# A change to a kernel

A Trainium2 kernel in raw Bass. Each change is traced through the code before it is run; then its result is given, and at the end why.

## The inputs

The reference program's inputs, by name, type and shape:

~~~text
L0_attn_x: float32 [8, 512, 256]
L0_attn_Wq: float32 [256, 256]
L0_attn_bq: float32 [256]
L0_attn_Wk: float32 [256, 256]
L0_attn_bk: float32 [256]
L0_attn_Wv: float32 [256, 256]
L0_attn_bv: float32 [256]
L0_attn_Wo: float32 [256, 256]
L0_attn_bo: float32 [256]
L0_ffn_w_gate: int32 [768, 256]
L0_ffn_w_up: int32 [768, 256]
L0_ffn_w_down: int32 [256, 768]
L1_attn_Wq: float32 [1024, 256]
L1_attn_Wk: float32 [1024, 256]
L1_attn_Wv: float32 [1024, 256]
L1_attn_Wo: float32 [256, 1024]
L1_ffn_W_r: float32 [256, 256]
L1_ffn_W_k: float32 [256, 256]
L1_ffn_W_v: float32 [256, 256]
L1_ffn_mu_r: float32 [256]
L1_ffn_mu_k: float32 [256]
~~~

## The kernel

This version passes the check below. Parts that the changes do not touch are left out, as marked.

~~~python
import numpy as np
import concourse.bass as bass
from concourse import mybir
from contextlib import ExitStack
F32 = mybir.dt.float32
F32R = mybir.dt.float32r
I32 = mybir.dt.int32
BF16 = mybir.dt.bfloat16
ALU = mybir.AluOpType
ACT = mybir.ActivationFunctionType
BATCH, T, D = 8, 512, 256
P = 128
NT = T // P
NC = D // P
# ... lines 15 to 19 left out
HID = 768
NM = HID // P
# ... lines 22 to 24 left out
NP1 = H1 // 2
# ... lines 26 to 28 left out
UNITS = 5
MASKED = -1.0e30
class Signal:
    def __init__(self, sem, per, before=0):
        self.sem, self.per, self.before = sem, per, before
    def at(self, i, n):
        return i * self.per + n + self.before
class Ring:
    def __init__(self, banks, full, free, before=0):
        self.banks, self.full, self.free = banks, full, free
        full.before, free.before = before, before + len(banks)
    def bank(self, n):
        return self.banks[n % len(self.banks)]
    def claim(self, i, n):
        return self.free.at(i, n - len(self.banks) + 1)
    def arrived(self, i, n):
        return self.full.at(i, n + 1)
# ... lines 46 to 55 left out
def uses(names):
    return {name: n for n, name in enumerate(names)}
def hold(nc, holder, ones):
    nc.gpsimd.tensor_tensor(holder, ones[:, 0:1], ones[:, 1:2], ALU.mult)
def mask_pair(pool, nc, probs, done):
    for part in (probs[:, :, 0:P], probs[:, 1:4:2, 384:512], probs[:, 4:5, 256:384]):
        n = part.shape[1]
        nc.gpsimd.affine_select(out=part, in_=part, compare_op=ALU.is_ge, fill=0.0, base=0,
                                pattern=[[0, n], [1, P]], channel_multiplier=-1).then_inc(done.sem, 1)
def program(nc, a):
    x_mid = nc.dram_tensor("x_mid", (BATCH, T, D), F32, kind="Internal").ap()
    tok = lambda ap, i: ap[i].rearrange("(t p) d -> p t d", p=P)
    with ExitStack() as ctx:
        psum = ctx.enter_context(nc.psum_tensor("psum", [P, 8, BANK], F32))
        banks = [psum[:, b, :] for b in range(8)]
        ident = ctx.enter_context(nc.sbuf_tensor("ident", [P, P], F32))
        expo = ctx.enter_context(nc.sbuf_tensor("expo", [P, NT], F32))
        with ExitStack() as memory:
            tail = phase1(nc, ctx, memory, a, x_mid, tok, banks, ident, expo)
        with ExitStack() as memory:
            phase2(nc, ctx, memory, a, x_mid, tok, banks, ident, expo, tail)
class Weights:
# ... lines 78 to 92 left out
    def low(self, dve, n):
        dve.wait_ge(self.high_done, n + 1)
        self.nc.vector.tensor_tensor(self.plan[n][2], self.raw(n), self.plan[n][1].bitcast(F32),
                                     ALU.subtract).then_inc(self.low_done, 1)
class Norm:
# ... lines 98 to 123 left out
    def apply(self, out, src, t):
        return self.nc.vector.tensor_scalar(out, src, self.mv[:, t, 0:1], self.rstd[:, t:t + 1],
                                            ALU.subtract, ALU.mult)
def product(nc, out, terms, chunks):
    todo = [(l, r, c) for c in range(chunks) for l, r in terms]
    for k, (l, r, c) in enumerate(todo):
        last = nc.tensor.matmul(out, l(c), r(c), start=(k == 0), stop=(k == len(todo) - 1))
    return last
def token_major(nc, out, x, w, t, cols, chunks):
    return product(nc, out, [(lambda c, p=p: p[:, c, t * P:(t + 1) * P], lambda c, q=q: q[:, c, cols])
                             for p, q in split_terms(*x, *w)], chunks)
def width_major(nc, out, x, w, cols, chunks):
    return product(nc, out, [(lambda c, q=q: q[:, c, cols], lambda c, p=p: p[:, c, :])
                             for p, q in split_terms(*x, *w)], chunks)
def phase1(nc, ctx, memory, a, x_mid, tok, banks, ident, expo):
# ... lines 139 to 144 left out
    def sig(name, per):
        return Signal(sem(name), per)
# ... lines 147 to 167 left out
    att = sbr("att", [P, NT, D])
# ... lines 169 to 174 left out
    dve_holder = sb("dve_holder", [P, len(banks)])
    act_holder = sb("act_holder", [P, len(banks)])
# ... lines 177 to 188 left out
    xT = [sb("xT" + s, [P, NC, T], F32R) for s in ("_hi", "_lo")]
    sb("probs_rest", [P, PSLOTS * UNITS * BANK - (4 + 4 * NT) * D - 2 * NC * T])
    front = [("qk", 0), ("qk", 1), ("bias", 0), ("v", 0), ("bias", 1), ("att_T", 0), ("att_T", 1), ("rope", 0), ("parts", 0),
             ("qk", 2), ("bias", 2), ("rope", 1), ("qk", 3), ("parts", 1), ("v", 1), ("bias", 3), ("rope", 2), ("o", 0),
             ("rope", 3), ("o", 1), ("stack", 0), ("parts", 2), ("stack", 1), ("parts", 3), ("o_stats",), ("stack", 2),
             ("o_norm",), ("stack", 3), ("x1_stats",)]
    fill = [[] for _ in range(H0)]
    fill[0] = [("v_bias", 0), ("x1_norm",)]
    fill[1] = [("x1_T", 0), ("x1_T", 1), ("v_bias", 1)]
    for m in range(NM):
        fill[2 * m + 2] += [("gate", m)]
        fill[2 * m + 3] += [("gated", m), ("up", m)]
        fill[2 * m + 4] += [("hidden", m)]
        fill[min(2 * m + 5, H0 - 1)] += [("hidden_parts", m)]
    heads = []
    for step in range(4):
        for j in range(4):
# ... lines 206 to 209 left out
            heads += fill[4 * step + j]
            heads += [("pv", step - 2)] if j == 1 and step >= 2 else []
            heads += [("outT", step - 2)] if j == 3 and step >= 2 else []
            heads += scores[3:5]
    last = [[("score", p, u) for u in range(UNITS)] for p in (6, 7)]
    heads += [("maxT", 3), ("x_stats",), ("down", 0), ("pv", 2), ("x_norm",)]
    heads += last[0][0:3] + [("down", 1), ("outT", 2)] + last[0][3:5] + last[1][0:3] + [("down", 2)] + last[1][3:5]
    heads += [("down", 3), ("x2_stats",), ("pv", 3), ("outT", 3)]
# ... lines 218 to 220 left out
    order = front + heads + [("x_T", t) for t in range(NT)] + [("x2_norm",), ("loaded",)]
    ffn = {"att_T", "o", "o_stats", "o_norm", "x1_stats", "x1_norm", "x1_T", "gate", "up", "gated", "hidden", "hidden_parts", "down", "x2_stats", "x2_norm"}
    first = {"x_stats", "x_norm", "x_T"}
    loading = {"load", "loaded"}
    attention = {name for name, *_ in order} - ffn - first - loading
    def run(pieces, stages):
        for name, *k in order:
# ... lines 228 to 230 left out
    def program(eng, pieces):
        run(pieces, [(first, 0)])
        run(pieces, [(first, 1), (attention, 0), (loading, 0)])
        with eng.Fori(1, BATCH - 1) as i:
            run(pieces, [(first, i + 1), (attention, i), (ffn, i - 1)])
        run(pieces, [(attention, BATCH - 1), (ffn, BATCH - 2)])
        tail_pieces[eng.engine] = pieces
    tail_pieces = {}
    d_names, s_names, e_names = [], [], []
    for name, *k in order:
        if name in ("x_T", "pv", "outT"):
# ... lines 242 to 254 left out
    du, su, eu = uses(d_names), uses(s_names), uses(e_names)
    ring_d = Ring(banks[0:3], sig("d_full", len(du)), sig("d_free", len(du)), before=NT)
    ring_s = Ring(banks[3:6], sig("s_full", len(su)), sig("s_free", len(su)))
    ring_e = Ring(banks[6:8], sig("e_full", len(eu)), sig("e_free", len(eu)))
    max_tiles = (((0, 0), (1, P)), ((2, 0),), ((3, 0),))
    assert all(len(u) % len(r.banks) == 0 for u, r in ((du, ring_d), (su, ring_s), (eu, ring_e)))
# ... lines 261 to 292 left out
    for c in range(NC):
        for g in range(2):
            cols = slice(g * HID, (g + 1) * HID)
            plan.append((a["wgu"][c * P:(c + 1) * P, cols], wgu[0][:, c, cols], wgu[1][:, c, cols], True))
    for m in range(NM):
        plan.append((a["wd"][m * P:(m + 1) * P, :], wd[0][:, m, :], wd[1][:, m, :], True))
    weights = Weights(nc, sem, plan, staging)
    block = memory.enter_context(nc.Block())
    @block.sync
    def _(sp):
        sp.dma_start(xin[:], tok(a["x"], 0)).then_inc(x_loaded.sem, 16)
        for n in range(len(plan)):
            weights.load(sp, n)
# ... lines 306 to 312 left out
        def next_x(i):
            sp.wait_ge(ring_d.full.sem, ring_d.arrived(i - 1, du["x_T", NT - 1]))
# ... lines 315 to 325 left out
        with sp.Fori(1, BATCH - 1) as i:
# ... lines 327 to 330 left out
        maxima(BATCH - 1)
        store(BATCH - 2)
        residual(BATCH - 1)
        tail_pieces[sp.engine] = {"store": lambda: store(BATCH - 1),
                                  "stored": lambda: sp.wait_ge(x_stored.sem, x_stored.at(BATCH, 0))}
    @block.gpsimd
    def _(pool):
# ... lines 338 to 345 left out
        for eye in (ident, identb):
            nc.gpsimd.affine_select(out=eye[:], in_=eye[:], compare_op=ALU.not_equal, fill=1.0, base=0,
                                    pattern=[[-1, P]], channel_multiplier=1).then_inc(consts, 1)
        nc.gpsimd.affine_select(out=causal[:], in_=causal[:], compare_op=ALU.is_ge, fill=MASKED, base=0,
# ... lines 350 to 353 left out
        def bias(i, t):
# ... lines 355 to 359 left out
            for e in range(2):
                s = sin[:, t, 8 * e:8 * e + 8].unsqueeze(1).broadcast_to([P, 2 * H0, 8])
                nc.gpsimd.tensor_tensor(r[:, :, e, :], x[:, :, 1 - e, :], s, ALU.mult).then_inc(rot_ready.sem, 1)
        def parts(i, t):
            pool.wait_ge(stack_hi.sem, stack_hi.at(i, 2 * t + 2))
            for k, (stack, lo) in enumerate(((stackq, 1), (stackk, 2))):
                st = stack[:, t % 2, :].rearrange("p (h r) -> p h r", r=ROW0)
                full = rop[:, t, k * D:(k + 1) * D].rearrange("p (h r) -> p h r", r=HD0)
                nc.gpsimd.tensor_tensor(st[:, :, lo * HD0:(lo + 1) * HD0], full,
                                        st[:, :, 0:HD0].bitcast(F32), ALU.subtract).then_inc(stack_ready.sem, 1)
# ... lines 370 to 374 left out
        def hidden(i, m):
            pool.wait_ge(hid_hi.sem, hid_hi.at(i, m + 1))
            nc.gpsimd.tensor_tensor(hT[1][:, m, :], hid[:, m % 2, :], hT[0][:, m, :].bitcast(F32),
                                    ALU.subtract).then_inc(hid_split.sem, 1)
# ... lines 379 to 382 left out
        program(pool, {
            "x_stats": lambda i: norm_x.gpsimd(pool, i, 0), "bias": bias, "parts": parts, "score": score,
            "o_stats": lambda i: norm_f.gpsimd(pool, i, 0), "x1_stats": lambda i: norm_f.gpsimd(pool, i, 1),
            "hidden_parts": hidden, "x2_stats": lambda i: norm_f.gpsimd(pool, i, 2), "x2_norm": x2})
        tail_pieces[pool.engine]["hidden_done"] = lambda: pool.wait_ge(hid_split.sem, hid_split.at(BATCH, 0))
    @block.scalar
    def _(act):
# ... lines 390 to 393 left out
        for n in range(NC):
            weights.high(act, n)
        act.wait_ge(consts, 11)
        nc.scalar.activation(identr[:], ident[:], ACT.Copy).then_inc(identr_ready, 1)
        for b in range(len(ring_s.banks)):
            nc.scalar.activation(act_holder[:, b:b + 1], expo[:, 0:1], ACT.Copy).then_inc(ring_s.free.sem, 1)
        def x_T(i, t):
            n = du["x_T", t]
            act.wait_ge(ring_d.full.sem, ring_d.arrived(i - 1, n))
            nc.scalar.activation(xT[0][:, :, t * P:(t + 1) * P],
# ... lines 404 to 437 left out
        def score(i, p, u):
            if u == 0 and p >= PSLOTS:
                act.wait_ge(ring_d.full.sem, ring_d.arrived(i, du["pv", (p - PSLOTS) // 2]))
# ... lines 441 to 460 left out
        program(act, {"load": lambda i, n: weights.high(act, n), "x_T": x_T, "qk": qk, "v": v, "parts": parts, "stack": stack, "maxT": row_max, "score": score,
                      "att_T": y_T("att_T"), "x1_T": y_T("x1_T"), "gate": gate, "hidden_parts": hidden_high})
    @block.vector
    def _(dve):
        for n in range(NC):
            weights.low(dve, n)
        dve.wait_ge(c_loaded, 64)
        dve.wait_ge(consts, 11)
        for b in range(len(ring_d.banks)):
            nc.vector.memset(dve_holder[:, b:b + 1], 0.0).then_inc(ring_d.free.sem, 1)
        for b in range(len(ring_d.banks), len(ring_d.banks) + len(ring_e.banks)):
            nc.vector.memset(dve_holder[:, b:b + 1], 0.0).then_inc(ring_e.free.sem, 1)
        def x_stats(i):
            dve.wait_ge(x_loaded.sem, x_loaded.at(i, 16))
            norm_x.statistics(dve, i, 0, lambda t: xin[:, t, :], EPS)
        def x_norm(i):
# ... lines 477 to 479 left out
        def x_T(i, t):
            n = du["x_T", t]
            dve.wait_ge(xT_hi.sem, xT_hi.at(i, t + 1))
            cols = slice(t * P, (t + 1) * P)
            nc.vector.tensor_tensor(xT[1][:, :, cols], ring_d.bank(n)[:, 0:NC * P].rearrange("p (c q) -> p c q", c=NC),
                                    xT[0][:, :, cols].bitcast(F32), ALU.subtract).then_inc(ring_d.free.sem, 1)
        def bias(i, t):
# ... lines 487 to 490 left out
            nc.vector.tensor_tensor(rop[:, t, :].rearrange("p (h r) -> p h r", r=HD0),
                                    qkb[:, t, :].rearrange("p (h r) -> p h r", r=HD0),
                                    c16, ALU.mult).then_inc(rope_cos.sem, 1)
        def v_bias(i, b):
            dve.wait_ge(ring_s.free.sem, ring_s.free.at(i, su["v", b] + 1))
            values = v0[:, 2 * b:2 * b + 2, :, 0:HD0]
            bias_v = b_qkv[:, 2 * D:3 * D].rearrange("p (h r) -> p h r", r=HD0)
            nc.vector.tensor_tensor(values, values, bias_v.unsqueeze(1).broadcast_to([P, 2, H0, HD0]),
# ... lines 499 to 503 left out
        def row_max(i, h):
            for b, tiles in enumerate(max_tiles):
                n = du["max", h, b]
# ... lines 507 to 510 left out
        def pv(i, g):
            n = du["pv", g]
            dve.wait_ge(ring_d.full.sem, ring_d.arrived(i, n))
            nc.vector.tensor_copy(outT[:], ring_d.bank(n)).then_inc(ring_d.free.sem, 1)
        def out_T(i, g):
            n = du["outT", g]
# ... lines 517 to 520 left out
            dst = att[:, :, 64 * g:64 * g + 64].rearrange("p t (j r) -> p t j r", r=HD0)
            nc.vector.tensor_tensor(dst, view[:, :, :, 0:HD0], rden[:].unsqueeze(3).broadcast_to([P, NT, 4, HD0]),
                                    ALU.mult).then_inc(ring_d.free.sem, 1)
        def y_T(name):
            def low(i, c):
                n = eu[name, c]
                dve.wait_ge(yT_hi.sem, yT_hi.at(i, (0 if name == "att_T" else NC) + c + 1))
                nc.vector.tensor_tensor(yT[1][:, c, :], ring_e.bank(n), yT[0][:, c, :].bitcast(F32),
                                        ALU.subtract).then_inc(ring_e.free.sem, 1)
            return low
        def o(i, b):
            n = eu["o", b]
            dve.wait_ge(ring_e.full.sem, ring_e.arrived(i, n))
            if b == 0:
                dve.wait_ge(res_loaded.sem, res_loaded.at(i, 16))
            nc.vector.tensor_tensor(xn[:, 2 * b:2 * b + 2, :], ring_e.bank(n).rearrange("p (t d) -> p t d", d=D),
                                    b_o[:].unsqueeze(1).broadcast_to([P, 2, D]), ALU.add).then_inc(ring_e.free.sem, 1)
        def o_stats(i):
            dve.wait_ge(ring_e.free.sem, ring_e.free.at(i, eu["o", 1] + 1))
            norm_f.statistics(dve, i, 0, lambda t: xn[:, t, :], EPS)
        def o_norm(i):
# ... lines 542 to 553 left out
        def gate(i, m):
            dve.wait_ge(th_ready.sem, th_ready.at(i, m + 1))
            nc.vector.scalar_tensor_tensor(out=gated[:, m % 2, :], in0=gated[:, m % 2, :], scalar=1.0,
                                           in1=ring_e.bank(eu["gate", m]), op0=ALU.add,
                                           op1=ALU.mult).then_inc(ring_e.free.sem, 1)
        def hidden(i, m):
# ... lines 560 to 564 left out
            nc.vector.tensor_tensor(hid[:, m % 2, :], ring_e.bank(n), gated[:, m % 2, :], ALU.mult).then_inc(ring_e.free.sem, 1)
# ... lines 566 to 574 left out
        program(dve, {
            "load": lambda i, n: weights.low(dve, n), "x_stats": x_stats, "x_norm": x_norm, "x_T": x_T, "bias": bias, "v_bias": v_bias, "rope": rope, "max": row_max, "pv": pv,
            "outT": out_T, "att_T": y_T("att_T"), "x1_T": y_T("x1_T"), "o": o, "o_stats": o_stats, "o_norm": o_norm,
# ... lines 578 to 580 left out
    def _(pe):
        pe.wait_ge(consts, 11)
        pe.wait_ge(identr_ready, 1)
        pe.wait_ge(weights.low_done, NC)
        def x_T(i, t):
            n = du["x_T", t]
            pe.wait_ge(ring_d.free.sem, ring_d.claim(i - 1, n))
            pe.wait_ge(xn_ready.sem, xn_ready.at(i, t + 1))
            for c in range(NC):
                last = nc.tensor.transpose(ring_d.bank(n)[:, c * P:(c + 1) * P], xin[:, t, c * P:(c + 1) * P], ident[:])
            last.then_inc(ring_d.full.sem, 1)
        def qk(i, t):
            n = su["qk", t]
            pe.wait_ge(ring_d.free.sem, ring_d.free.at(i - 1, du["x_T", t] + 1))
            pe.wait_ge(ring_s.free.sem, ring_s.claim(i, n))
            token_major(nc, ring_s.bank(n), xT, wqkv, t, slice(0, 2 * D), NC).then_inc(ring_s.full.sem, 1)
        def v(i, b):
            n = su["v", b]
            pe.wait_ge(ring_s.free.sem, ring_s.claim(i, n))
            for t in (2 * b, 2 * b + 1):
                last = token_major(nc, ring_s.bank(n)[:, (t % 2) * D:(t % 2 + 1) * D], xT, wqkv, t, slice(2 * D, 3 * D), NC)
            last.then_inc(ring_s.full.sem, 1)
        def stack(i, t):
            pe.wait_ge(stack_ready.sem, stack_ready.at(i, 2 * t + 2))
            for k, st in (("q", stackq), ("k", stackk)):
                for half in range(2):
                    n = su["stack", t, k, half]
                    pe.wait_ge(ring_s.free.sem, ring_s.claim(i, n))
                    for b in range(4):
                        p = 4 * half + b
                        last = nc.tensor.matmul(ring_s.bank(n)[:, b * P:(b + 1) * P], st[:, t % 2, p * P:(p + 1) * P], identr[:],
                                                start=True, stop=True)
                    last.then_inc(ring_s.full.sem, 1)
        def row_max(i, h):
# ... lines 615 to 617 left out
            for b, tiles in enumerate(max_tiles):
                n = du["max", h, b]
                pe.wait_ge(ring_d.free.sem, ring_d.claim(i, n))
                for t, c0 in tiles:
                    nc.tensor.matmul(ring_d.bank(n)[:, c0:c0 + (t + 1) * P], qT[rows, h // 2, t * P:(t + 1) * P],
                                     kT[rows, h // 2, 0:(t + 1) * P], start=True, stop=False)
                    last = nc.tensor.matmul(ring_d.bank(n)[:, c0 + t * P:c0 + (t + 1) * P], identb[:], causal[:],
                                            start=False, stop=True)
                last.then_inc(ring_d.full.sem, 1)
        def max_T(i, g):
# ... lines 628 to 630 left out
            pe.wait_ge(ring_d.free.sem, ring_d.free.at(i, du["max", 4 * g + 3, 2] + 1))
            for t in range(NT):
                last = nc.tensor.transpose(ring_s.bank(n)[0:4, t * P:(t + 1) * P], rowmax[:, t, 4 * g:4 * g + 4], ident[:])
            last.then_inc(ring_s.full.sem, 1)
        def score(i, p, u):
# ... lines 636 to 640 left out
            for e in range(2):
                at = 2 * (p // 2) + e
                for kt in range(NT):
                    unit, c0, c1 = unit_cols(e, kt)
                    if unit == u:
                        last = nc.tensor.matmul(ring_s.bank(n)[:, c0:c1], kT[rows, at, kt * P:(kt + 1) * P],
                                                qT[rows, at, kt * P:T], start=True, stop=True)
            last.then_inc(ring_s.full.sem, 1)
        def pv(i, g):
            n = du["pv", g]
            pe.wait_ge(ring_d.free.sem, ring_d.claim(i, n))
            pe.wait_ge(masked.sem, masked.at(i, 3 * (2 * g + 2)))
            for kt in range(NT):
                for j in range(4):
                    h = 4 * g + j
                    u, c0, c1 = unit_cols(j // 2, kt)
                    last = nc.tensor.matmul(ring_d.bank(n)[32 * j:32 * j + 32, kt * P:T], v0[:, kt, h, :],
                                            probs[:, (2 * g + j % 2) % PSLOTS, u, c0:c1], start=(kt == 0),
                                            stop=(kt == NT - 1), tile_position=(0, 32 * j))
            last.then_inc(ring_d.full.sem, 1)
        def out_T(i, g):
            n = du["outT", g]
            pe.wait_ge(ring_d.free.sem, ring_d.claim(i, n))
            pe.wait_ge(ring_d.free.sem, ring_d.free.at(i, du["pv", g] + 1))
            for t in range(NT):
                last = nc.tensor.transpose(ring_d.bank(n)[:, t * P:(t + 1) * P], outT[:, t * P:(t + 1) * P], ident[:])
            last.then_inc(ring_d.full.sem, 1)
        def y_T(name, src):
            def transposes(i, c):
                n = eu[name, c]
                pe.wait_ge(ring_e.free.sem, ring_e.claim(i, n))
                if name == "att_T":
                    pe.wait_ge(ring_d.free.sem, ring_d.free.at(i, du["outT", 3] + 1))
                else:
                    pe.wait_ge(yn_ready.sem, yn_ready.at(i, NT))
                for t in range(NT):
                    last = nc.tensor.transpose(ring_e.bank(n)[:, t * P:(t + 1) * P], src[:, t, c * P:(c + 1) * P], ident[:])
                last.then_inc(ring_e.full.sem, 1)
            return transposes
        def o(i, b):
            n = eu["o", b]
            pe.wait_ge(ring_e.free.sem, ring_e.claim(i, n))
            pe.wait_ge(ring_e.free.sem, ring_e.free.at(i, eu["att_T", NC - 1] + 1))
            for t in (2 * b, 2 * b + 1):
                last = token_major(nc, ring_e.bank(n)[:, (t % 2) * D:(t % 2 + 1) * D], yT, wo, t, slice(0, D), NC)
            last.then_inc(ring_e.full.sem, 1)
        def hidden_half(name, k):
            def products(i, m):
# ... lines 689 to 693 left out
                cols = slice(k * HID + m * P, k * HID + (m + 1) * P)
                width_major(nc, ring_e.bank(n), yT, wgu, cols, NC).then_inc(ring_e.full.sem, 1)
            return products
        def down(i, t):
# ... lines 698 to 702 left out
            last = token_major(nc, ring_e.bank(n)[:, (t % 2) * D:(t % 2 + 1) * D], hT, wd, t, slice(0, D), NM)
            if t % 2:
                last.then_inc(ring_e.full.sem, 1)
        program(pe, {"loaded": lambda i: pe.wait_ge(weights.low_done, len(plan)), "x_T": x_T, "qk": qk, "v": v, "stack": stack, "max": row_max, "maxT": max_T, "score": score, "pv": pv,
                     "outT": out_T, "att_T": y_T("att_T", att), "x1_T": y_T("x1_T", xn), "o": o, "gate": hidden_half("gate", 0),
                     "up": hidden_half("up", 1), "down": down})
    return [piece for piece in order if piece[0] in ffn], tail_pieces
def phase2(nc, ctx, memory, a, x_mid, tok, banks, ident, expo, tail):
# ... lines 711 to 716 left out
    def sig(name, per):
        return Signal(sem(name), per)
# ... lines 719 to 721 left out
    wo = [sb("wo" + s, [P, NP1, D], F32R) for s in ("_hi", "_lo")]
# ... lines 723 to 725 left out
    xT = [sb("xT" + s, [P, NC, T], F32R) for s in ("_hi", "_lo")]
# ... lines 727 to 733 left out
    att = sbr("att", [P, T])
# ... lines 735 to 739 left out
    mix = sbr("mix", [P, 2, T])
    mixk = [sbr("mixk" + s, [P, NC, T], F32R) for s in ("_hi", "_lo")]
    with ExitStack() as shared:
        mixr = [shared.enter_context(nc.sbuf_tensor("l1_mixr" + s, [P, NC, T], F32R, side="right")) for s in ("_hi", "_lo")]
    kact = [sbr("kact" + s, [P, NC, T], F32R) for s in ("_hi", "_lo")]
    sig_r = sbr("sig_r", [P, NT, D])
    relu = dx
    pool_holder = sb("pool_holder", [P, NP1])
    dve_holder = sb("dve_holder", [P, len(banks)])
    act_holder = sb("act_holder", [P, len(banks)])
    norm_x = Norm(nc, sb, sig, expo, "x", 1)
    norm_f = Norm(nc, sb, sig, expo, "f", 3)
# ... lines 752 to 761 stand in the diff
        projected = [("q", step), ("k", step)] if step < NP1 else []
        order += scores[0:2] + projected[0:1] + scores[2:4]
        order += [("att", step - 3)] if step >= 3 else []
        order += [("kact", step - 7)] if step >= 7 else []
        order += [("o", step - 4)] if step >= 4 else []
        order += early.get(step, [])
# ... lines 768 to 776 stand in the diff
        for name, *k in order:
            for names, i in stages:
                if name in names and name in pieces:
                    pieces[name](i, *k)
    tail_order, tail_pieces = tail
    high = lambda *numbers: [("high", n) for n in numbers]
    low = lambda *numbers: [("low", n) for n in numbers]
    between = {("att_T", NC - 1): high(0, 1, 2, 3, 4), ("o_stats",): low(0), ("x1_stats",): low(1), ("x1_T", NC - 1): high(5, 6),
               ("hidden_parts", 0): low(2), ("hidden_parts", 1): low(3) + high(7), ("hidden_parts", 2): low(4) + high(8),
               ("hidden_parts", 3): low(5) + high(9), ("hidden_parts", 4): [("x_stats",)] + high(10),
               ("hidden_parts", 5): [("constants",), ("x_norm",)], ("down", 0): low(6, 7) + [("x_T", t) for t in range(NT)],
               ("down", 1): low(8, 9, 10) + high(11, 12, 13) + low(11, 12, 13) + high(14, 15) + low(14, 15)}
    def program(eng, pieces):
        for name, *k in tail_order:
            if name in tail_pieces[eng.engine]:
                tail_pieces[eng.engine][name](BATCH - 1, *k)
            for added, *k in between.get((name, *k), []):
                if added in pieces:
                    pieces[added](0, *k)
        if "ready" in pieces:
            pieces["ready"]()
        run(pieces, [(first, 1), (attention, 0)])
        with eng.Fori(1, BATCH - 1) as i:
# ... lines 800 to 810 stand in the diff
    x_loaded = sig("x_loaded", 16)
    res_loaded = sig("res_loaded", 16)
    x_stored = sig("x_stored", 16)
    xn_ready = sig("xn_ready", NT)
    xT_hi = sig("xT_hi", NT)
    yn_ready = sig("yn_ready", NT)
    x3_ready = sig("x3_ready", 1)
    x4_ready = sig("x4_ready", 1)
    proj_hi = sig("proj_hi", 4 * NP1)
    k_twice = sig("k_twice", 2 * NP1)
    exped = sig("exped", 2 * NP1)
    masked = sig("masked", 3 * NP1)
    summed = sig("summed", 3 * NP1)
    rden_ready = sig("rden_ready", NP1)
    attT_hi = sig("attT_hi", NP1)
    att_split = sig("att_split", NP1)
# ... lines 827 to 841 left out
    for c in range(NP1):
        plan.append((a["wo1"][c * P:(c + 1) * P, :], wo[0][:, c, :], wo[1][:, c, :], False))
    weights = Weights(nc, sem, plan, staging)
    block = memory.enter_context(nc.Block())
    @block.sync
    def _(sp):
        sp.dma_start(xin[:], tok(x_mid, 0)).then_inc(x_loaded.sem, 16)
        for n in range(len(plan)):
            weights.load(sp, n)
        tail_pieces[sp.engine]["store"]()
        tail_pieces[sp.engine]["stored"]()
        def next_x(i):
            sp.wait_ge(ring_d.full.sem, ring_d.arrived(i - 1, du["x_T", NT - 1]))
# ... lines 855 to 864 left out
        with sp.Fori(1, BATCH - 1) as i:
# ... lines 866 to 868 left out
        store(BATCH - 2)
        residual(BATCH - 1)
        store(BATCH - 1)
        sp.wait_ge(x_stored.sem, x_stored.at(BATCH, 0))
    @block.gpsimd
    def _(pool):
        def score(i, p, u):
            if u == UNITS - 1:
# ... lines 877 to 883 left out
                if p >= 2:
                    pool.wait_ge(ring_d.full.sem, ring_d.arrived(i, du["den", p - 2]))
# ... lines 886 to 891 left out
        def att_low(i, p):
            pool.wait_ge(attT_hi.sem, attT_hi.at(i, p + 1))
            nc.gpsimd.tensor_tensor(attT[1][:, p % 2, :], att[:], attT[0][:, p % 2, :].bitcast(F32),
                                    ALU.subtract).then_inc(att_split.sem, 1)
        def mixed(i, c):
            for k, dst in enumerate((mixr, mixk)):
                pool.wait_ge(mix_hi.sem, mix_hi.at(i, 2 * c + k + 1))
                nc.gpsimd.tensor_tensor(dst[1][:, c, :], mix[:, k, :], dst[0][:, c, :].bitcast(F32),
                                        ALU.subtract).then_inc(mix_split.sem, 1)
        def key(i, c):
            pool.wait_ge(kact_hi.sem, kact_hi.at(i, c + 1))
            nc.gpsimd.tensor_tensor(kact[1][:, c, :], relu[:, c, :], kact[0][:, c, :].bitcast(F32),
                                    ALU.subtract).then_inc(kact_split.sem, 1)
# ... lines 905 to 909 left out
        program(pool, {
            "constants": constants, "x_stats": lambda i: norm_x.gpsimd(pool, i, 0), "score": score, "att": att_low,
            "att_last": lambda i: att_low(i, NP1 - 1),
            "o_stats": lambda i: norm_f.gpsimd(pool, i, 0), "x3_stats": lambda i: norm_f.gpsimd(pool, i, 1),
            "mix": mixed, "kact": key, "x4_stats": lambda i: norm_f.gpsimd(pool, i, 2)})
    @block.scalar
    def _(act):
        act.dma_start(mu[:], a["mu"]).then_inc(c_loaded, 16)
        for b in range(len(ring_s.banks)):
            nc.scalar.activation(act_holder[:, b:b + 1], expo[:, 0:1], ACT.Copy).then_inc(ring_s.free.sem, 1)
        def x_T(i, t):
            n = du["x_T", t]
            act.wait_ge(ring_d.full.sem, ring_d.arrived(i - 1, n))
            nc.scalar.activation(xT[0][:, :, t * P:(t + 1) * P],
# ... lines 924 to 930 left out
        def projected(name, dst):
            def high(i, p):
                n = du[name, p]
# ... lines 934 to 938 left out
        def score(i, p, u):
            if u == 0 and p >= 2:
                act.wait_ge(ring_d.full.sem, ring_d.arrived(i, du["den", p - 2]))
# ... lines 942 to 949 left out
        def att_high(i, p):
            act.wait_ge(ring_d.free.sem, ring_d.free.at(i, du["den", p] + 1))
            nc.scalar.activation(attT[0][:, p % 2, :], att[:], ACT.Copy).then_inc(attT_hi.sem, 1)
        def mixed(i, c):
            for k, dst in enumerate((mixr, mixk)):
                act.wait_ge(mix_ready.sem, mix_ready.at(i, 2 * c + k + 1))
                nc.scalar.activation(dst[0][:, c, :], mix[:, k, :], ACT.Copy).then_inc(mix_hi.sem, 1)
# ... lines 957 to 960 left out
        def key(i, c):
            act.wait_ge(sq_ready.sem, sq_ready.at(i, c + 1))
            nc.scalar.activation(kact[0][:, c, :], relu[:, c, :], ACT.Copy).then_inc(kact_hi.sem, 1)
        program(act, {"high": lambda i, n: weights.high(act, n), "x_T": x_T, "v": v, "q": projected("q", qs), "k": projected("k", ks), "score": score, "att": att_high,
                      "att_last": lambda i: att_high(i, NP1 - 1),
                      "mix": mixed, "r": receptance, "kact": key})
    @block.vector
    def _(dve):
        for b, ring in enumerate((ring_d, ring_d, ring_d, ring_f, ring_o, ring_o)):
            nc.vector.memset(dve_holder[:, b:b + 1], 0.0).then_inc(ring.free.sem, 1)
        def ready():
            dve.wait_ge(c_loaded, 16)
            dve.wait_ge(consts, 3)
        def x_stats(i):
            dve.wait_ge(x_loaded.sem, x_loaded.at(i, 16))
            norm_x.statistics(dve, i, 0, lambda t: xin[:, t, :], EPS)
        def x_norm(i):
            dve.wait_ge(norm_x.rstd_ready.sem, norm_x.rstd_ready.at(i, 1))
            for t in range(NT):
                norm_x.apply(xin[:, t, :], xin[:, t, :], t).then_inc(xn_ready.sem, 1)
        def x_T(i, t):
            n = du["x_T", t]
# ... lines 983 to 989 stand in the diff
            for e in range(2):
                half, other = slice(64 * e, 64 * e + 64), slice(64 - 64 * e, 128 - 64 * e)
                low = nc.vector.tensor_tensor(qs[other, slot, e, :], ring_d.bank(n)[half, :], qs[half, slot, e, :].bitcast(F32),
                                              ALU.subtract)
            low.then_inc(ring_d.free.sem, 1)
        def k(i, p):
            n, slot = du["k", p], p % 2
            halves = [(slice(64 * e, 64 * e + 64), slice(64 - 64 * e, 128 - 64 * e)) for e in range(2)]
            dve.wait_ge(proj_hi.sem, proj_hi.at(i, 4 * p + 4))
            for e, (half, other) in enumerate(halves):
                low = nc.vector.tensor_tensor(kl[half, slot, e, :], ring_d.bank(n)[half, :], ks[half, slot, e, :].bitcast(F32),
                                              ALU.subtract)
            low.then_inc(ring_d.free.sem, 1)
            for e, (half, other) in enumerate(halves):
                nc.vector.tensor_copy(ks[other, slot, e, :], ks[half, slot, e, :].bitcast(F32)).then_inc(k_twice.sem, 1)
        def den(i, p):
            if p >= 1:
                dve.wait_ge(att_split.sem, att_split.at(i, p))
            dve.wait_ge(ring_d.full.sem, ring_d.arrived(i, du["den", p]))
            nc.vector.reciprocal(att[:], ring_d.bank(du["den", p])).then_inc(rden_ready.sem, 1)
            dve.wait_ge(rden_ready.sem, rden_ready.at(i, p + 1))
            nc.vector.tensor_tensor(att[:], att[:], ring_d.bank(du["pv", p]), ALU.mult).then_inc(ring_d.free.sem, 2)
        o_half = lambda t: ring_o.bank(t // 2)[:, (t % 2) * D:(t % 2 + 1) * D]
        def o_stats(i):
            dve.wait_ge(ring_o.full.sem, ring_o.arrived(i, 1))
            norm_f.statistics(dve, i, 0, o_half, EPS)
        def o_norm(i):
            dve.wait_ge(norm_f.rstd_ready.sem, norm_f.rstd_ready.at(i, 1))
            for t in range(NT):
                norm_f.apply(xn[:, t, :], o_half(t), t).then_inc((normed, ring_o.free)[t % 2].sem, 1)
            dve.wait_ge(res_loaded.sem, res_loaded.at(i, 16))
            dve.wait_ge(normed.sem, normed.at(i, NT // 2))
            dve.wait_ge(ring_o.free.sem, ring_o.free.at(i, 2))
            nc.vector.tensor_tensor(x3[:], x3[:], xn[:], ALU.add).then_inc(x3_ready.sem, 1)
        def x3_stats(i):
            dve.wait_ge(x3_ready.sem, x3_ready.at(i, 1))
            norm_f.statistics(dve, i, 1, lambda t: x3[:, t, :], EPS)
        def x3_norm(i):
# ... lines 1028 to 1030 left out
        def x3_T(i, c):
            n = fu["x3_T", c]
            dve.wait_ge(ring_f.full.sem, ring_f.arrived(i, n))
            nc.vector.tensor_copy(xs[:, c, 1:T + 1], ring_f.bank(n)).then_inc(ring_f.free.sem, 1)
        def mixed(i, c):
            dve.wait_ge(ring_f.free.sem, ring_f.free.at(i, fu["x3_T", c] + 1))
            nc.vector.tensor_tensor(dx[:, c, :], xs[:, c, 1:T + 1], xs[:, c, 0:T], ALU.subtract).then_inc(dx_ready.sem, 1)
# ... lines 1038 to 1040 left out
            for k in range(2):
                nc.vector.scalar_tensor_tensor(out=mix[:, k, :], in0=dx[:, c, :], scalar=mu[:, k, c:c + 1],
                                               in1=xs[:, c, 0:T], op0=ALU.mult, op1=ALU.add).then_inc(mix_ready.sem, 1)
# ... lines 1044 to 1048 left out
        def key(i, c):
            n = fu["key", c]
# ... lines 1051 to 1053 left out
            nc.vector.tensor_tensor(relu[:, c, :], relu[:, c, :], relu[:, c, :], ALU.mult).then_inc(sq_ready.sem, 1)
        def out(i, b):
            n = fu["out", b]
            dve.wait_ge(gate_ready.sem, gate_ready.at(i, b + 1))
            dve.wait_ge(ring_f.full.sem, ring_f.arrived(i, n))
            nc.vector.scalar_tensor_tensor(out=xn[:, 2 * b:2 * b + 2, :].rearrange("p t d -> p (t d)"),
                                           in0=sig_r[:, 2 * b:2 * b + 2, :].rearrange("p t d -> p (t d)"), scalar=1.0,
                                           in1=ring_f.bank(n), op0=ALU.add, op1=ALU.mult).then_inc(ring_f.free.sem, 1)
        def x4_stats(i):
            dve.wait_ge(ring_f.free.sem, ring_f.free.at(i, fu["out", 1] + 1))
            norm_f.statistics(dve, i, 2, lambda t: xn[:, t, :], 4 * EPS)
        def x4_norm(i):
            dve.wait_ge(norm_f.rstd_ready.sem, norm_f.rstd_ready.at(i, 3))
            for t in range(NT):
# ... lines 1068 to 1074 stand in the diff
    def _(pe):
        def ready():
            pe.wait_ge(consts, 3)
            pe.wait_ge(weights.low_done, len(plan))
        def x_T(i, t):
            n = du["x_T", t]
            pe.wait_ge(ring_d.free.sem, ring_d.claim(i - 1, n))
# ... lines 1082 to 1088 stand in the diff
                pe.wait_ge(ring_d.free.sem, ring_d.free.at(i - 1, du["x_T", NT - 1] + 1))
            pe.wait_ge(ring_s.free.sem, ring_s.claim(i, n))
            token_major(nc, ring_s.bank(n), xT, wv, t, slice(b * BANK, (b + 1) * BANK), NC).then_inc(ring_s.full.sem, 1)
        def projected(name, w):
            def products(i, p):
                n = du[name, p]
                pe.wait_ge(ring_d.free.sem, ring_d.claim(i, n))
                width_major(nc, ring_d.bank(n), xT, w, slice(p * P, (p + 1) * P), NC).then_inc(ring_d.full.sem, 1)
            return products
        def score(i, p, u):
            slot, n = p % 2, su["score", p, u]
# ... lines 1100 to 1102 left out
            for e in range(2):
                for kt in range(NT):
                    unit, c0, c1 = unit_cols(e, kt)
                    if unit == u:
# ... lines 1107 to 1109 left out
                        last = nc.tensor.matmul(bank, kl[:, slot, e, kt * P:(kt + 1) * P], qs[:, slot, e, kt * P:T],
                                                start=False, stop=True)
            last.then_inc(ring_s.full.sem, 1)
        def pv(i, p):
            n = du["pv", p]
            pe.wait_ge(masked.sem, masked.at(i, 3 * p + 3))
            pe.wait_ge(ring_d.free.sem, ring_d.claim(i, n))
            for kt in range(NT):
                for e in range(2):
                    u, c0, c1 = unit_cols(e, kt)
                    last = nc.tensor.matmul(ring_d.bank(n)[64 * e:64 * e + 64, kt * P:T], v1[:, kt, 2 * p + e, :],
                                            probs[:, p % 2, u, c0:c1], start=(kt == 0), stop=(kt == NT - 1),
                                            tile_position=(0, 64 * e))
            last.then_inc(ring_d.full.sem, 1)
        def den(i, p):
            n = du["den", p]
            pe.wait_ge(summed.sem, summed.at(i, 3 * p + 3))
            pe.wait_ge(ring_d.free.sem, ring_d.claim(i, n))
            for cols in (slice(0, P), slice(P, T)):
                for e in range(2):
                    weights = keysum[:, p % 2, e, :] if cols.start else probs[:, p % 2, unit_cols(e, 0)[0], cols]
                    last = nc.tensor.matmul(ring_d.bank(n)[64 * e:64 * e + 64, cols], ones[:], weights,
                                            start=True, stop=True, tile_position=(0, 64 * e))
            last.then_inc(ring_d.full.sem, 1)
        def o(i, p):
            if p == 0:
                pe.wait_ge(ring_o.free.sem, ring_o.claim(i, 1))
            pe.wait_ge(att_split.sem, att_split.at(i, p + 1))
            for t in range(NT):
                terms = split_terms(*attT, *wo)
                for k, (l, r) in enumerate(terms):
                    ends = p == NP1 - 1 and t % 2 == 1 and k == len(terms) - 1
                    last = nc.tensor.matmul(ring_o.bank(t // 2)[:, (t % 2) * D:(t % 2 + 1) * D],
                                            l[:, p % 2, t * P:(t + 1) * P], r[:, p, :],
                                            start=(p == 0 and t % 2 == 0 and k == 0), stop=ends)
                if ends:
                    last.then_inc(ring_o.full.sem, 1)
        def x3_T(i, c):
            n = fu["x3_T", c]
            pe.wait_ge(ring_f.free.sem, ring_f.claim(i, n))
            pe.wait_ge(yn_ready.sem, yn_ready.at(i, NT))
            for t in range(NT):
                last = nc.tensor.transpose(ring_f.bank(n)[:, t * P:(t + 1) * P], xn[:, t, c * P:(c + 1) * P], ident[:])
            last.then_inc(ring_f.full.sem, 1)
        def tokens(name, x, cols, ready, count):
            def products(i, b):
                n = fu[name, b]
                pe.wait_ge(ring_f.free.sem, ring_f.claim(i, n))
                pe.wait_ge(ready.sem, ready.at(i, count))
                for t in (2 * b, 2 * b + 1):
                    last = token_major(nc, ring_f.bank(n)[:, (t % 2) * D:(t % 2 + 1) * D], x, wrkv, t, cols, NC)
                last.then_inc(ring_f.full.sem, 1)
            return products
        def key(i, c):
            n = fu["key", c]
# ... lines 1165 to 1171 stand in the diff
    import concourse.bacc as bacc
    from concourse.bass_utils import run_bass_kernel_spmd
    x = {k: np.asarray(v) for k, v in inputs.items()}
    theta = (1.0 / np.float32(10000.0) ** (np.arange(0, HD0, 2, dtype=np.float32) / HD0)).astype(np.float32)
    angle = np.arange(1, T + 1, dtype=np.float32)[:, None] * theta[None, :]
    cos, sin = np.cos(angle), np.sin(angle)
    arrays = {
        "x": x["L0_attn_x"],
        "wqkv": np.concatenate([x["L0_attn_Wq"].T, x["L0_attn_Wk"].T, x["L0_attn_Wv"].T], axis=1),
        "b_qkv": np.concatenate([x["L0_attn_bq"], x["L0_attn_bk"], x["L0_attn_bv"]]),
        "wo": x["L0_attn_Wo"].T, "b_o": x["L0_attn_bo"],
# ... lines 1183 to 1191 left out
    a["out"] = nc.dram_tensor("out_x", (BATCH, T, D), F32, kind="ExternalOutput").ap()
    program(nc, a)
    return run_bass_kernel_spmd(nc, [arrays], core_ids=[0]).results[0]["out_x"]
~~~

## The check

Each version is built for the chip and then run in the instruction-level simulator with its race detector on. The run must end, and the outputs must be finite and agree with the reference within bounds. A version can fail by a data race, a semaphore race, a deadlock, NaN or inf, wrong values, a read of memory that it has not written, or a refusal by the build. The simulator fills memory that was never written with NaN and refuses most reads of bytes that still belong to an earlier tile.

## Change 1, to the kernel above

~~~diff
--- before.py
+++ after.py
@@ -752,10 +752,10 @@
     flat = probs[:].rearrange("p a b c -> p (a b c)")
     staging = [flat[:, s * F1:(s + 1) * F1] for s in range(2 * UNITS * BANK // F1)]
     values = [("v", t, b) for t in range(NT) for b in range(2)]
-    order = [("att_last",)] + values[0:2] + [("q", 0)] + values[2:3] + [("o_last",), ("k", 0)] + values[3:5]
-    order += [("o_stats",)] + values[5:6] + [("o_norm",)]
+    order = [("pv_last",)] + values[0:1] + [("den_last",)] + values[1:2] + [("q", 0)] + values[2:3] + [("k", 0)] + values[3:4]
+    order += [("att_last",)] + values[4:5] + [("o_last",)] + values[5:6] + [("o_stats",)]
     early = {3: [("x3_T", 0)], 6: [("r", 1)]}
-    fill = {1: values[6:8] + [("x3_stats",)], 2: [("x3_norm",)], 3: [("x3_T", 1), ("mix", 0)], 4: [("mix", 1)],
+    fill = {1: values[6:8] + [("o_norm",), ("x3_stats",)], 2: [("x3_norm",)], 3: [("x3_T", 1), ("mix", 0)], 4: [("mix", 1)],
             5: [("r", 0), ("x_stats",)], 6: [("key", 0), ("x_norm",)], 7: [("key", 1)]}
     for step in range(1, NP1 + 1):
         scores = [("score", step - 1, u) for u in range(UNITS)]
@@ -768,9 +768,9 @@
         order += projected[1:2] + scores[4:5]
         order += fill.get(step, [])
         order += [("pv", step - 2), ("den", step - 2)] if step >= 2 else []
-    order += [("pv", NP1 - 1), ("att", NP1 - 2), ("out", 0), ("o", NP1 - 3), ("den", NP1 - 1), ("o", NP1 - 2),
-              ("out", 1), ("x_T", 0), ("x_T", 1), ("x_T", 2), ("x_T", 3), ("x4_stats",), ("x4_norm",)]
-    mixing = {"att_last", "o_last", "o_stats", "o_norm", "x3_stats", "x3_norm", "x3_T", "mix", "r", "key", "kact", "out", "x4_stats", "x4_norm"}
+    order += [("out", 0), ("att", NP1 - 2), ("o", NP1 - 3), ("out", 1)] + [("x_T", t) for t in range(NT)]
+    order += [("o", NP1 - 2), ("x4_stats",), ("x4_norm",)]
+    mixing = {"pv_last", "den_last", "att_last", "o_last", "o_stats", "o_norm", "x3_stats", "x3_norm", "x3_T", "mix", "r", "key", "kact", "out", "x4_stats", "x4_norm"}
     first = {"x_stats", "x_norm", "x_T"}
     attention = {name for name, *_ in order} - mixing - first
     def run(pieces, stages):
@@ -800,11 +800,12 @@
             run(pieces, [(first, i + 1), (attention, i), (mixing, i - 1)])
         run(pieces, [(attention, BATCH - 1), (mixing, BATCH - 2)])
         run(pieces, [(mixing, BATCH - 1)])
-    du = uses([u for u in order if u[0] in ("x_T", "q", "k", "pv", "den")])
+    du = uses([u for u in order if u[0] in ("x_T", "q", "k", "pv", "den")] + [("pv", NP1 - 1), ("den", NP1 - 1)])
     su = uses([u for u in order if u[0] in ("v", "score")])
     fu = uses([u for u in order if u[0] in ("x3_T", "r", "key", "out")])
     ou = uses([("o", 0), ("o", 1)])
-    ring_d = Ring(banks[0:3], sig("d_full", len(du)), sig("d_free", len(du)), before=NT)
+    ring_d = Ring(banks[0:3], sig("d_full", len(du)), sig("d_free", len(du)), before=NT + 2)
+    counted = lambda i, t: 3 if isinstance(i, int) and i == 0 and t == NT - 1 else 1
     ring_s = Ring(banks[3:5], sig("s_full", len(su)), sig("s_free", len(su)))
     ring_f = Ring(banks[5:6], sig("f_full", len(fu)), sig("f_free", len(fu)))
     ring_o = Ring(banks[6:8], sig("o_full", len(ou)), sig("o_free", len(ou)))
@@ -983,7 +984,7 @@
             dve.wait_ge(xT_hi.sem, xT_hi.at(i, t + 1))
             cols = slice(t * P, (t + 1) * P)
             nc.vector.tensor_tensor(xT[1][:, :, cols], ring_d.bank(n)[:, 0:NC * P].rearrange("p (c q) -> p c q", c=NC),
-                                    xT[0][:, :, cols].bitcast(F32), ALU.subtract).then_inc(ring_d.free.sem, 1)
+                                    xT[0][:, :, cols].bitcast(F32), ALU.subtract).then_inc(ring_d.free.sem, counted(i, t))
         def q(i, p):
             n, slot = du["q", p], p % 2
             dve.wait_ge(proj_hi.sem, proj_hi.at(i, 4 * p + 2))
@@ -1068,7 +1069,7 @@
                 norm_f.apply(xn[:, t, :], xn[:, t, :], t).then_inc(normed.sem, 1)
             dve.wait_ge(normed.sem, normed.at(i, NT // 2 + NT))
             nc.vector.tensor_tensor(x3[:], x3[:], xn[:], ALU.add).then_inc(x4_ready.sem, 1)
-        program(dve, {"ready": ready, "low": lambda i, n: weights.low(dve, n), "x_stats": x_stats, "x_norm": x_norm, "x_T": x_T, "q": q, "k": k, "den": den,
+        program(dve, {"ready": ready, "low": lambda i, n: weights.low(dve, n), "x_stats": x_stats, "x_norm": x_norm, "x_T": x_T, "q": q, "k": k, "den": den, "den_last": lambda i: den(i, NP1 - 1),
                       "o_stats": o_stats, "o_norm": o_norm, "x3_stats": x3_stats, "x3_norm": x3_norm, "x3_T": x3_T,
                       "mix": mixed, "r": receptance, "key": key, "out": out, "x4_stats": x4_stats, "x4_norm": x4_norm})
     @block.tensor
@@ -1082,7 +1083,7 @@
             pe.wait_ge(xn_ready.sem, xn_ready.at(i, t + 1))
             for c in range(NC):
                 last = nc.tensor.transpose(ring_d.bank(n)[:, c * P:(c + 1) * P], xin[:, t, c * P:(c + 1) * P], ident[:])
-            last.then_inc(ring_d.full.sem, 1)
+            last.then_inc(ring_d.full.sem, counted(i, t))
         def v(i, t, b):
             n = su["v", t, b]
             if n == 0:
@@ -1165,7 +1166,8 @@
             pe.wait_ge(ring_f.free.sem, ring_f.claim(i, n))
             width_major(nc, ring_f.bank(n), mixk, wrkv, slice(D + c * P, D + (c + 1) * P), NC).then_inc(ring_f.full.sem, 1)
         program(pe, {"ready": ready, "x_T": x_T, "v": v, "q": projected("q", wq), "k": projected("k", wk), "score": score, "pv": pv,
-                     "den": den, "o": o, "o_last": lambda i: o(i, NP1 - 1), "x3_T": x3_T, "key": key,
+                     "den": den, "pv_last": lambda i: pv(i, NP1 - 1), "den_last": lambda i: den(i, NP1 - 1),
+                     "o": o, "o_last": lambda i: o(i, NP1 - 1), "x3_T": x3_T, "key": key,
                      "r": tokens("r", mixr, slice(0, D), mix_split, 2 * NC),
                      "out": tokens("out", kact, slice(2 * D, 3 * D), kact_split, NC)})
 def kernel(**inputs):
~~~

### Trace

1. The diff, hunk by hunk.
- Hunk 1: `order` now opens with new pieces `pv_last` and `den_last`; `att_last`, `o_last`, `o_stats` move later; `o_norm` moves into `fill[1]`.
- Hunk 2: `("pv", NP1 - 1)` and `("den", NP1 - 1)` leave the end of `order`; `("o", NP1 - 2)` moves behind the four `x_T`; `mixing` gains the two new names.
- Hunk 3: `du` puts the last `pv` and `den` after the `x_T` entries; `ring_d` (banks 0 to 2, `d_full`, `d_free`) gets `before=NT + 2`; `counted` is new.
- Hunk 4: the VectorE `x_T` increments `d_free` by `counted(i, t)`.
- Hunk 5: VectorE gains `den_last`.
- Hunk 6: the TensorE `x_T` increments `d_full` by `counted(i, t)`.
- Hunk 7: TensorE gains `pv_last` and `den_last`.

2. Sizes. `H1` is left out. `("kact", step - 7)` must run for c = 0, 1, so the steps reach 8, and `len(du)` = 4·NP1 + 4 = 36 divides by 3 banks; NP1 = 8 fits both. New `du`: q, k, pv0..6, den0..6 take 0 to 29 (k7 = 27, pv6 = 28, den6 = 29), `x_T` 30 to 33, pv7 = 34, den7 = 35. `full.before` = 6, `free.before` = 9. So `arrived(i, n)` = 36i + n + 7 and `claim(i, n)` = 36i + n + 7.

3. Does the jump of `counted` cover the missing pv7 and den7 of batch −1? `x_T(0, t)` is called as `pieces[added](0, *k)`, a Python int. It uses `arrived(i - 1, n)` = −36 + 30 + t + 7 = 1, 2, 3, 4. `d_full` goes 1, 2, 3, 6, so each wait is met, and q0 of batch 0 makes 7 = `arrived(0, 0)`. `d_free` starts at 3 from the memsets and goes 4, 5, 6, 9. The claims of `x_T(0, t)` are 1 to 4; the last needs the first VectorE `x_T`, whose bank 30 % 3 = 0 is the bank of 33. q0 claims 7, k0 claims 8, q1 claims 9, all met only by the single step from 6 to 9. `v` waits `free.at(-1, 34)` = 7, met by the same increment. One instruction meets each wait, so the opening balances.

4. First `run`, `(first, 1), (attention, 0)`. Entries 0 to 29 of batch 0 bring `d_full` to 36 and `d_free` to 39. `x_T(1, t)` has i = 1, `counted` gives 1, and the counts become 40 and 43. `x_T(1, 0)` claims 37, the release of k7 (27 % 3 = 0 = 30 % 3). `x_T(1, 1)` claims 38, inside the `then_inc(ring_d.free.sem, 2)` of den6, which frees banks 1 and 2 together. Consistent.

5. Loop trip i = 1. `pv_last(0)` claims 34 + 7 = 41, the release of `x_T(1, 1)` on bank 1 = 34 % 3. `den_last(0)` claims 42, bank 2. VectorE waits `arrived(0, 35)` = 42, and `d_full` = 40 + 2 = 42. `d_free` becomes 45 = 36 + 9. q0 of batch 1 claims 43 (`x_T(1, 3)`, bank 0); k0 claims 44 (bank 1), met by the +2 of `den_last`. Trip i = 4 is the same shifted by 108: `pv_last(3)` claims 149 with `d_free` at 151. The steady state works because `x_T(i + 1)` supplies entries 30 to 33 of batch i in every trip.

6. Do the moved reads of `pv_last` and `den_last` race with the next batch? They read `v1[:, kt, 14..15, :]`, `probs[:, 1]` and `keysum[:, 1]`. On TensorE they precede `("v", 0, 1)` and all scores of the next batch. The Trainium skill, in "TensorE: Matmul & The Clock Gate", states that matmuls start and end in program order, so a later `ring_s.full` increment covers them. The waits of the ScalarE `v` and `score` and of the GpSimd `score` are partly left out; nothing is concluded from them.

7. `att` and `attT`. `den_last(i)` waits `att_split.at(i, 7)`, given by `("att", 6)` in the trip before, so `att` is read out before the reciprocal overwrites it. `att_last` waits `free.at(i, 36)`, the +2 of `den_last`. It writes `attT` slot 1, last read by `o(5)`, which TensorE runs ahead of den7. den0 of the next batch follows `o_last` on TensorE, and `o_last` waits `att_split.at(i, 8)`. Each overwrite has its wait.

8. Engine orders in the new opening. VectorE: `den_last`, q0, k0, `o_stats`, q1, k1, `o_norm`, `x3_stats`. ScalarE: v, v, q0, v, k0, v, `att_last`. TensorE reaches `o_last` after the fifth v; the `att_split` it needs comes from GpSimd after the ScalarE `att_last`, which depends only on earlier pieces. `o(0)` at step 4 claims `ring_o` after `o_norm` at step 1. `norm_f` keeps its sequence 0, 1, 2. The loop body of the sync engine is left out. The printed lines show no cycle here.

9. The last trips. The loop ends at i = 6, whose `x_T(7)` fills entries 30 to 33 of batch 6. Then `run(pieces, [(attention, BATCH - 1), (mixing, BATCH - 2)])`: `pv_last(6)` claims 216 + 41 = 257 with `d_free` at 259, which is met, and `d_free` becomes 261 = 36·7 + 9, `d_full` 258 = 36·7 + 6. `first` is absent from this call, so no `x_T(8)` runs. Entries 0 to 29 of batch 7 end with `d_free` = 291 and `d_full` = 288.

10. Does anything supply entries 30 to 33 of batch 7? `run(pieces, [(mixing, BATCH - 1)])` starts on TensorE with `pv_last(7)`: first `masked.at(7, 24)`, which is met, then `pe.wait_ge(ring_d.free.sem, ring_d.claim(i, n))` with 252 + 34 + 7 = 293. `d_free` stands at 291. The only later printed increment is in the VectorE `den_last(7)`, which first waits `arrived(7, 35)` = 294 on `d_full`, standing at 288 and raised only by the blocked TensorE. `counted` gives 3 only for i == 0 and sits in `x_T`, which does not run here. Before the change the `x_T` entries were last in `du`, so skipping them harmed no wait; now two entries lie behind the gap of four. The gap is NT whatever NP1 is. Both waits can never be met; ScalarE (`att_last`, 297), GpSimd and the final store stall behind them.

11. Build. No buffer is added and no operand changes in shape or dtype; increments of 3 are plain integers like the existing 2. The largest count waited on rises only to 297.

12. Weighing. The opening and the steady trips balance, and the moved reads are ordered as far as the printed lines go. The riskiest earlier access, the overwrite of `v1` and `probs` slot 1 after `pv_last`, rests on matmul order. The certain fault, on every schedule, is TensorE waiting for `d_free` ≥ 293 in `pv_last(7)` while the count stops at 291. The run is expected to hang in the final `mixing` pass.

Verdict before the run: it deadlocks (chance of passing: 2 in 100).

### Result

The version deadlocked.

~~~text
DeadlockException: Deadlock detected!
simulate(): machine quiescent with 57 timeline(s) still parked — deadlock:
  core 0 I-5007: parked on SemWait { wait: SyncWait { sync_type: semaphore, id: 174, ant_name: Some("l1_x4_ready"), wait_mode: sem_ge_imm, wait_value: Some(8), wait_reg: None }, receive_overhead_ns: 0 }
  core 0 I-5544: parked on SemWait { wait: SyncWait { sync_type: semaphore, id: 181, ant_name: Some("l1_attT_hi"), wait_mode: sem_ge_imm, wait_value: Some(64), wait_reg: None }, receive_overhead_ns: 35 }
  core 0 I-6484: parked on SemWait { wait: SyncWait { sync_type: semaphore, id: 160, ant_name: Some("l1_d_free"), wait_mode: sem_ge_imm, wait_value: Some(297), wait_reg: None }, receive_overhead_ns: 8 }
[cut]
~~~

## Trying a fix

Step 10 found this fault. `l1_d_free` parked at 297 is the ScalarE `att_last(7)`; `l1_attT_hi` at 64 and `l1_x4_ready` at 8 are its followers. Batch 7 needs the four absent `x_T` counts on both semaphores, and `den(7, 6)` is their last predecessor.

~~~diff
--- before.py
+++ after.py
@@ -807,4 +807,5 @@
     ring_d = Ring(banks[0:3], sig("d_full", len(du)), sig("d_free", len(du)), before=NT + 2)
     counted = lambda i, t: 3 if isinstance(i, int) and i == 0 and t == NT - 1 else 1
+    skipped = lambda i, p: NT if isinstance(i, int) and i == BATCH - 1 and p == NP1 - 2 else 0
     ring_s = Ring(banks[3:5], sig("s_full", len(su)), sig("s_free", len(su)))
     ring_f = Ring(banks[5:6], sig("f_full", len(fu)), sig("f_free", len(fu)))
@@ -1010,5 +1011,5 @@
             nc.vector.reciprocal(att[:], ring_d.bank(du["den", p])).then_inc(rden_ready.sem, 1)
             dve.wait_ge(rden_ready.sem, rden_ready.at(i, p + 1))
-            nc.vector.tensor_tensor(att[:], att[:], ring_d.bank(du["pv", p]), ALU.mult).then_inc(ring_d.free.sem, 2)
+            nc.vector.tensor_tensor(att[:], att[:], ring_d.bank(du["pv", p]), ALU.mult).then_inc(ring_d.free.sem, 2 + skipped(i, p))
         o_half = lambda t: ring_o.bank(t // 2)[:, (t % 2) * D:(t % 2 + 1) * D]
         def o_stats(i):
@@ -1132,5 +1133,5 @@
                     last = nc.tensor.matmul(ring_d.bank(n)[64 * e:64 * e + 64, cols], ones[:], weights,
                                             start=True, stop=True, tile_position=(0, 64 * e))
-            last.then_inc(ring_d.full.sem, 1)
+            last.then_inc(ring_d.full.sem, 1 + skipped(i, p))
         def o(i, p):
             if p == 0:
~~~

In batch 7 `den(7, 6)` now raises `d_full` from 287 to 292 and `d_free` from 289 to 295. The claims 293 and 294 need that release, which frees banks 1 and 2. `d_full` then reaches 294 and `d_free` 297, as the last waits ask. Earlier waits, at most 288 and 291, still need the same instructions. The risk is a fault in the final pass or wrong values that the deadlock hid; the steady trips already ran, so it weighs little. Chance of passing: 88 in 100.

The patched version passed the check.

The run ends and passes, so the check found no second fault behind the deadlock; the patched version was not run on a chip. The patch cures: banks 1 and 2 are released by the very VectorE instruction whose increment grows, and no overlap or part of the change is given up. Lowering the batch 7 waits by `NT` instead was not run. The claim of `pv_last(7)` would fall to 289, which is met before `den(7, 6)` releases bank 1, so that claim would no longer guard the bank; the wait of `o(7, 6)` for `att_split`, ahead of it on TensorE, would have to. The line that waits for `l1_x4_ready` is left out; its increment, at the end of the VectorE `x4_norm(7)`, stands behind the stalled `den_last(7)`.

## Why change 1 failed

A wait on a ring indexed by `i * per + n` assumes that every entry before n has been counted, whether or not its piece runs. Hunk 3 of the change put two entries behind the `x_T` entries of `du`, and the last `attention` call runs no `x_T`. Before the change those entries came last in `du`, so no wait lay behind the gap. A chip would hang too; the Trainium skill, "Debugging Trainium Hangs", names unsatisfiable semaphore waits as a cause of hangs.

The trace in hindsight. Step 10 decided it, and its numbers recount correctly; the printed part of the message shows the 297 of `att_last(7)`, while the 293 of `pv_last(7)` comes from the code; the message's 64 on `l1_attT_hi` confirms NP1 = 8, which step 2 inferred with `H1` left out. Steps 2 and 4 misplace k7: in `du` q7 is 24, k7 is 25, pv5 is 26 and den5 is 27, so the claim 37 of `x_T(1, 0)` is met by the +2 of den5 (35 to 37, bank 0), not by the release of k7; the counts and the verdict do not change. Step 11's 297 is the largest wait on `ring_d` only: `ring_s` has 48 entries per batch, so its waits in batch 7 lie above 336. Steps 6 and 8 rested on left-out ScalarE, GpSimd and sync lines, and step 10's stalled store is also left out. The patched version keeps the same `order` and changes only increments, so its pass shows that the simulator found no race in the moved `v1`, `probs` and `att` accesses.

To carry over. When pieces move in a semaphore ring indexed by `i * per + n`, list for the first and the last batch which entries are never executed, and check that every wait placed after such a gap is still reachable, on both the full and the free count.
